# Sliding-window attention with sink keys, then an int8-quantised feed-forward layer

A Trainium2 kernel in raw Bass, and a series of changes to it. Each change is traced through the code, then its result is given.

The kernel normalises 16 batches of 256 tokens, projects them to queries, keys and values as fp16 high and low parts, and runs attention in 64 units `u`, one per batch and key/value head. A unit has 9 steps of 32 queries against 64 keys: 4 sink keys and a 60-key window. TensorE writes scores to banks 2 and 3, VectorE adds the mask and finds the peaks, GpSimd subtracts them, ScalarE takes the exponential, and `p_transpose` and `pv` turn the probabilities into outputs for the projection and the feed-forward part. Most per-unit SBUF buffers have two halves chosen by `u % 2`, and the eight PSUM banks are shared among the phases. The engines are ordered against each other by hand-written semaphores, most of whose counts grow with the unit or the batch.

## The inputs

The reference program's inputs, by name, type and shape:

~~~text
L0_attn_x: float32 [16, 256, 256]
L0_attn_wq: float32 [2048, 256]
L0_attn_wk: float32 [512, 256]
L0_attn_wv: float32 [512, 256]
L0_attn_wo: float32 [256, 2048]
L0_ffn_weight: float32 [256, 256]
L0_ffn_bias: float32 [256]
~~~

## The kernel

This version passes the check below. Parts that the changes do not touch are left out, as marked.

~~~python
from contextlib import ExitStack
import concourse.bass as bass
from concourse import mybir
F32 = mybir.dt.float32
F16 = mybir.dt.float16
BF16 = mybir.dt.bfloat16
I32 = mybir.dt.int32
ALU = mybir.AluOpType
ACT = mybir.ActivationFunctionType
AX = mybir.AxisListType
B, T, D = 16, 256, 256
H, KV, HD = 16, 4, 128
NT = 9
STEP, WIN, KEYS = 28, 32, 64
P_UP = 32768.0
MAGIC = 12582912.0
NU = B * KV
FIRST = 7
CHUNKS = [(0, 8), (8, 9)]
PAIRS = [(0, 0), (0, 1), (1, 0)]
BANK_Q = (0, 1)
BANK_S = (2, 3)
BANK_PT = 2
BANK_F = 3
BANK_O = (4, 5)
BANK_KV = 6
BANK_OUT = 7
KV_TILE = ((0, 0), (1, 0), (1, 1), (0, 1))
def q0_of(s):
    return 0 if s == 0 else STEP * s + 4
def output_pieces(j):
    out = []
    for s in range(NT):
        c0, c1 = max(q0_of(s), 128 * j), min(q0_of(s + 1), 128 * j + 128)
        if c0 < c1:
            out.append((s, c0, c1))
    return out
def build(nc, x_d, wq_d, wk_d, wv_d, wo_d, wf_d, bias_d, mask_d, idh_d, idb_d, idf_d, out_d):
    with ExitStack() as ctx:
        def sb(name, shape, dt):
            return ctx.enter_context(nc.sbuf_tensor(name, shape, dt))
        def sem(name):
            return ctx.enter_context(nc.semaphore(name))
        X = sb("X", [128, 2 * B, D], F32)
# ... lines 45 to 69 left out
        osc = sb("osc", [128, 1], F32)
        ft = sb("ft", [128, 8], F32)
        cst = sb("cst", [128, 4], F32)
        st = sb("st", [128, 2, 2, 6], F32)
        mv = sb("mv", [128, 2, 2, 2], F32)
        rs = sb("rs", [128, 2, 2, 2], F32)
        xn = sb("xn", [128, 2, D], F32)
        xhl = sb("xhl", [128, 2, 2, D], F16)
        xT = sb("xT", [128, 2, 2, 2, T], F16)
        Qs = sb("Qs", [128, 2, 2, NT * 128], F16)
        Kw = sb("Kw", [128, 2, KV, 2, 8, KEYS], F16)
        Vn = sb("Vn", [128, 2, 2, 512], F16)
        VW0 = sb("VW0", [128, 8, 2, 512], F16)
        VW = [VW0[:, :, :, :],
              big[:, :, :].rearrange("p g n -> p (g n)").bitcast(F16).rearrange("p (w l n) -> p w l n", w=8, l=2)]
        Sm = sb("Sm", [128, 2, NT, KEYS], F32)
        mx = sb("mx", [128, 2, NT], F32)
        sm = sb("sm", [128, 2, NT], F32)
        sg = sb("sg", [128, 2, NT], F32)
        rr = sb("rr", [128, 2, NT], F32)
        E = sb("E", [128, 2, NT, KEYS], F32)
        Pn = small[:, :, 0:NT * KEYS].rearrange("p u (s k) -> p u s k", k=KEYS)
        PP = sb("PP", [128, 2, NT, 2, KEYS], F16)
        PT = sb("PT", [128, 2, 1024], F16)
        OT = pool16[:, 0:4096].rearrange("p (u l h t) -> p u l h t", u=2, l=2, h=4)
# ... lines 95 to 104 left out
        kept = nc.dram_tensor("values", (2, T, 2, 512), F16).ap()
        ps = ctx.enter_context(nc.psum_tensor("ps", [128, 8, 512], F32))
        banks = [ps[:, i, :] for i in range(8)]
        def half(i, dt):
            return banks[i].bitcast(dt)
# ... lines 110 to 121 left out
        ft_ps, fm_ps = sem("ft_ps"), sem("fm_ps")
        out_last_ps = [[sem(f"out_last_ps{g}{t}") for t in range(2)] for g in range(KV)]
        ln_h = sem("ln_h")
        k_h, v_h, q_h, expd = sem("k_h"), sem("v_h"), sem("q_h"), sem("expd")
        p_h, o_h = sem("p_h"), sem("o_h")
        f_t = sem("f_t")
        cst_ok, ln_st, ln_xn, xt_ok = sem("cst_ok"), sem("ln_st"), sem("ln_xn"), sem("xt_ok")
        osc_ok, esc_ok = sem("osc_ok"), sem("esc_ok")
        k_l, v_l, q_l = sem("k_l"), sem("v_l"), sem("q_l")
        s_m, s_mx, p_r = sem("s_m"), sem("s_mx"), sem("p_r")
        pt_ok, o_l = sem("pt_ok"), sem("o_l")
        f_x2, f_st, f_xn, f_s, f_xr, f_xq = (sem("f_x2"), sem("f_st"), sem("f_xn"), sem("f_s"),
                                             sem("f_xr"), sem("f_xq"))
        f_y, f_z, wf_s = sem("f_y"), sem("f_z"), sem("wf_s")
        z_ok, ld_z = sem("z_ok"), sem("ld_z")
        ln_rs, ln_l, s_d, p_n, p_l = (sem("ln_rs"), sem("ln_l"), sem("s_d"),
                                            sem("p_n"), sem("p_l"))
        f_d, f_n, f_pk = sem("f_d"), sem("f_n"), sem("f_pk")
        f_rs, f_o, f_xb = sem("f_rs"), sem("f_o"), sem("f_xb")
        TILES = ["k", "v"] + [f"q{g}" for g in range(KV)] + [f"o{g}" for g in range(KV)]
        SCALES = {"q0": 0, "q1": 1, "q2": 2, "q3": 3, "k": 4, "v": 5, "o": 6}
        SUMS_ORDER = ("k", "q0", "v", "q1", "q2", "q3", "o")
        SCALE_OPS = 3
# ... lines 145 to 149 left out
        def w_tile(name):
            if name[0] == "o":
                return wo32[:, int(name[1]), :].rearrange("p (h d) -> p h d", h=4)
            if name[0] == "q":
                return big[:, int(name[1]), :].rearrange("p (k r) -> p k r", k=2)
            return small[:, "kv".index(name), :].rearrange("p (k r) -> p k r", k=2)
        def w_loaded(name):
            return {"k": ld_k, "v": ld_v}.get(name) or (ld_o if name[0] == "o" else ld_q)[int(name[1])]
# ... lines 158 to 166 left out
        def all_sums(name):
            return banks[BANK_OUT if name == "o" else BANK_O[1]][:, SCALES[name]:SCALES[name] + 1]
        x_v = x_d.rearrange("b (t p) d -> b p t d", p=128)
        out_v = out_d.rearrange("b (t p) d -> b p t d", p=128)
        wk_v = wk_d.rearrange("(k p) r -> p k r", p=128)
        wv_v = wv_d.rearrange("(k p) r -> p k r", p=128)
        wq_v = wq_d.rearrange("(k p) (g r) -> g p k r", p=128, g=KV)
        wo_v = wo_d.rearrange("(g h p) d -> g p h d", p=128, g=KV)
        b_v = bass.AP(bias_d.tensor, bias_d.offset, [[0, 128], [1, D]])
        def q_views(p, f):
            src = bass.AP(ps, 512 * BANK_Q[f], [[4096, 128], [256, 2], [STEP, NT], [1, 32]])
            dst = [bass.AP(Qs, ((p * 2 + l) * NT * 128) + 64 * f, [[4 * NT * 128, 128], [32, 2], [128, NT], [1, 32]])
                   for l in range(2)]
            return src, dst
        def k_bank(b, f):
            return BANK_F if (b, f) == (0, 0) else BANK_KV
        def k_views(b, f):
            src = bass.AP(ps, 512 * k_bank(b, f), [[4096, 128], [256, 2], [STEP, 8], [1, KEYS - 4]])
            snk = bass.AP(ps, 512 * k_bank(b, f), [[4096, 128], [256, 2], [0, 8], [1, 4]])
            return src, snk, [Kw[:, b % 2, 2 * f:2 * f + 2, l] for l in range(2)]
        def v_bank(b, t):
            return {(0, 1): BANK_OUT, (1, 1): BANK_F}.get((b, t), BANK_KV)
        def o_bank(u, j):
            return (BANK_Q if u in (NU - 3, NU - 1) else BANK_O)[j]
        def o_view(u, j):
            return banks[o_bank(u, j)][:, :].rearrange("p (h q) -> p h q", h=4), slice(128 * j, 128 * j + 128)
        def out_view(b, t):
            if b == B - 1:
                return banks[(BANK_OUT, BANK_F)[t]][:, 0:256]
            return banks[BANK_OUT][:, t * 256:t * 256 + 256]
        def xq_view(b, t):
            bank = {B - 2: BANK_PT, B - 1: (BANK_KV, BANK_O[0])[t]}.get(b, BANK_F)
            return half(bank, BF16)[:, 0:512].rearrange("p (k t) -> p k t", k=2)[:, :, t * 128:t * 128 + 128]
        def fm_view(b, t):
            bank = {B - 3: BANK_O[0], B - 2: BANK_PT, B - 1: (BANK_KV, BANK_O[0])[t]}.get(b, BANK_F)
            return banks[bank][:, t * 256:t * 256 + 256]
        def pt_bank(u):
            return BANK_KV if u in (NU - 4, NU - 3, NU - 1) else BANK_PT
        def at(lag, t):
            return (t - lag) // KV if t >= lag and (t - lag) % KV == 0 and (t - lag) // KV < B else None
        block = ctx.enter_context(nc.Block())
        @block.sync
        def _(sp):
            def load_x(b):
                sp.dma_start(X[:, 2 * b:2 * b + 2, :], x_v[b]).then_inc(ld_x[b], 16)
            def v_windows(b):
# ... lines 213 to 227 left out
                for i in range(2):
                    for ls, row in ((slice(0, 2), 0), (slice(0, 1), 64)):
# ... lines 230 to 233 left out
                        sp.dma_start(to[row:row + 4], sinks).then_inc(vw[i][p], 16)
                        sp.dma_start(to[row + 4:row + KEYS], keys).then_inc(vw[i][p], 16)
            def store(b):
                p = b % 2
                sp.wait_ge(f_o, 2 * b + 2 if b < B - 3 else B - 3 + b + 1)
                sp.dma_start(out_v[b], yo[:, p]).then_inc(out[p], 16)
            load_x(0)
            sp.dma_start(w_tile("k"), wk_v).then_inc(ld_k, 16)
            sp.dma_start(idh[:, :], idh_d).then_inc(ld_idh, 16)
            sp.dma_start(w_tile("q0"), wq_v[0]).then_inc(ld_q[0], 16)
            sp.dma_start(w_tile("v"), wv_v).then_inc(ld_v, 16)
            load_x(1)
            sp.dma_start(w_tile("q1"), wq_v[1]).then_inc(ld_q[1], 16)
            sp.dma_start(mask[:, :, :], mask_d).then_inc(ld_mask, 16)
            sp.dma_start(w_tile("q2"), wq_v[2]).then_inc(ld_q[2], 16)
            sp.dma_start(w_tile("q3"), wq_v[3]).then_inc(ld_q[3], 16)
# ... lines 250 to 274 left out
        def _(pe):
            def scale_sums(name):
                if name == "k":
                    pe.wait_ge(cst_ok, 3)
                else:
                    pe.wait_ge(w_s[SUMS_ORDER[SUMS_ORDER.index(name) - 1]], 1)
                if name == "o":
                    pe.wait_ge(v_l, 2)
                n = KV if name == "o" else 1
                pe.wait_ge(w_am[name], n)
                for c in range(SCALES[name], SCALES[name] + n):
                    a = pe.matmul(all_sums(name), small_ones[:, :], am[:, c:c + 1], start=(c == SCALES[name]), stop=(c == SCALES[name] + n - 1))
                a.then_inc(w_all[name], 1)
            def x_transpose(b):
                pe.wait_ge(ln_l, b + 1)
                if b:
                    pe.wait_ge(s_m, 2 if b == 1 else 4 * (b - 1))
                v = half(BANK_F, F16).rearrange("p (k l t) -> p k l t", k=2, l=2)
                for k in range(2):
                    for l in range(2):
                        for t in range(2):
                            a = pe.transpose(v[:, k, l, t * 128:t * 128 + 128], xhl[:, t, l, k * 128:k * 128 + 128], idh[:, :])
                a.then_inc(xt_ps, 1)
# ... lines 298 to 314 left out
                    for xl, wl in PAIRS:
                        n += 1
                        a = pe.matmul(banks[v_bank(b, t)][:, :], xT[:, b % 2, k, xl, t * 128:t * 128 + 128], WvT[:, k, wl, :],
                                      start=(n == 1), stop=(n == 6))
                a.then_inc(v_ps, 1)
            def q_fill(u, f):
                b, g = divmod(u, KV)
                if u:
                    pe.wait_ge(q_l, 2 * (u - 1) + f + 1)
                if b == 0:
                    pe.wait_ge(w_l[f"q{g}"], f + 1)
                if f == 0 and g == 0:
                    pe.wait_ge(xt_ok, b + 1)
                if f == 0 and u == 10:
                    pe.wait_ge(wf_s, 14)
                for j in range(2):
                    h = 4 * g + 2 * f + j
                    n = 0
                    for k in range(2):
                        for wl, xl in PAIRS:
                            n += 1
                            a = pe.matmul(banks[BANK_Q[f]][:, j * 256:j * 256 + 256], WqT[:, k, wl, h * 128:h * 128 + 128],
                                          xT[:, b % 2, k, xl, :], start=(n == 1), stop=(n == 6))
                a.then_inc(q_ps, 1)
            def scores(u):
                b, g = divmod(u, KV)
                p = u % 2
                pe.wait_ge(q_l, 2 * u + 2)
                if g in (0, 2):
                    pe.wait_ge(k_l, 2 * b + g // 2 + 1)
                for c, (s0, s1) in enumerate(CHUNKS):
                    if u >= NU - 2:
                        pe.wait_ge(pt_ok, NU - 4)
                        pe.wait_ge(s_m, u)
                        if c == 1 and u == NU - 2:
                            f_free(u - 1)
                    elif c == 0 and u > 1:
                        pe.wait_ge(pt_ok, u - 1)
                    elif u == 1:
                        pe.wait_ge(s_m, 1)
                    if c == 1 and u == 0:
                        pe.wait_ge(k_l, 1)
                    if c == 1 and 0 < u < NU - 2:
                        f_free(u - 1)
                    for s in range(s0, s1):
                        w = max(s - 1, 0)
                        for n, (ql, kl) in enumerate(PAIRS):
                            a = pe.matmul(banks[BANK_S[c]][:, (s - s0) * KEYS:(s - s0 + 1) * KEYS],
                                          Qs[:, p, ql, s * 128:s * 128 + 128], Kw[:, b % 2, g, kl, w, :],
                                          start=(n == 0), stop=(n == 2))
                    a.then_inc(s_ps, 1)
            def f_free(t):
                b, g = divmod(t, KV)
                if t == 1:
                    pe.wait_ge(xt_ok, 2)
                elif t == 2:
                    pe.wait_ge(v_l, 4)
                elif t == 8:
                    pe.wait_ge(wf_s, 13)
                elif g == 3 and b + 2 < B:
                    pe.wait_ge(xt_ok, b + 3)
                elif at(9, t) is not None:
                    pe.wait_ge(f_t, at(9, t) + 1)
                elif at(10, t) is not None and t < NU - 2:
                    pe.wait_ge(f_y, 2 * at(10, t) + 2)
            def kv_fill(t):
                b, g = divmod(t, KV)
                if g == 0:
                    pe.wait_ge(xt_ok, b + 2)
                pe.wait_ge(k_l if g < 2 else v_l, 2 * b + (2, 3, 3, 4)[g])
                kind, n = KV_TILE[g]
                (v_fill if kind else k_fill)(b + 1, n)
            def p_transpose(u):
                p = u % 2
                pe.wait_ge(p_l, u + 1)
                if u == NU - 4:
                    pe.wait_ge(k_l, 2 * B)
                elif u == NU - 3:
                    pe.wait_ge(pt_ok, u)
                elif u == NU - 1:
                    pe.wait_ge(pt_ok, u - 1)
                else:
                    pe.wait_ge(s_m, u + 2)
                v = half(pt_bank(u), F16).rearrange("p (h q) -> p h q", h=4)
                for s in reversed(range(NT)):
                    a = pe.transpose(v[:, :, STEP * s:STEP * s + 32], PP[:, p, s].rearrange("p l k -> p (l k)"), idh[:, :])
                a.then_inc(pt_ps, 1)
            def pv(u, j):
                b, g = divmod(u, KV)
                if j == 0:
                    pe.wait_ge(pt_ok, u + 1)
                    if g == 0 and b < 2:
                        pe.wait_ge(z_ok, 1) if b == 0 else pe.wait_ge(ld_z, 16)
                if g == 0:
                    pe.wait_ge(vw[j][b % 2], 64 * (b // 2 + 1))
                if u == NU - 3:
                    pe.wait_ge(q_l, 2 * (NU - 1) + j + 1)
                elif u > NU - 3:
                    pe.wait_ge(o_l, 2 * u + j - 3)
                    if u == NU - 2 and j == 0:
                        pe.wait_ge(f_y, 2 * (B - 2))
                elif u:
                    pe.wait_ge(o_l, 2 * u + j - 1)
                elif j == 1:
                    pe.wait_ge(w_s["q3"], 1)
                for s, c0, c1 in output_pieces(j):
                    w = max(s - 1, 0)
                    o = banks[o_bank(u, j)][:, :].rearrange("p (h q) -> p h q", h=4)[:, :, c0 - 128 * j:c1 - 128 * j]
                    pt = PT[:, u % 2].rearrange("p (h q) -> p h q", h=4)[:, :, c0:c1]
                    pe.matmul(o, VW[b % 2][:, w, 0, g * 128:g * 128 + 128], pt, start=True, stop=False)
                    a = pe.matmul(o, VW[b % 2][:, w, 1, g * 128:g * 128 + 128], pt, start=False, stop=True)
                a.then_inc(o_ps, 1)
# ... lines 427 to 444 left out
            def out_last(g, t, heads=range(4)):
                u = NU - KV + g
                pe.wait_ge(o_l, 2 * u + t + 1)
                if g == 0:
                    pe.wait_ge(f_x2, B - 1) if t == 0 else pe.wait_ge(s_m, NU)
                for h in heads:
                    for n, (ol, wl) in enumerate(PAIRS):
# ... lines 452 to 456 left out
            def ffn_t(b):
# ... lines 458 to 460 left out
                else:
                    pe.wait_ge(s_m, 4 * b + 10)
                for t in range(2):
                    for k in range(2):
                        a = pe.transpose(xq_view(b, t)[:, k, :], xq[:, t, k * 128:k * 128 + 128], idb[:, :])
                a.then_inc(ft_ps, 1)
            def ffn_mm(b):
# ... lines 468 to 470 left out
                if b < B - 3:
                    pe.wait_ge(s_m, 4 * b + 11)
                elif b == B - 3:
                    pe.wait_ge(o_l, 2 * (NU - 4) + 1)
# ... lines 475 to 487 left out
            def ffn_last_mm(t):
                pe.wait_ge(f_t, B + t)
                for k in range(2):
                    a = pe.matmul(fm_view(B - 1, t), xqT[:, k, t * 128:t * 128 + 128], WfT[:, k, :], start=(k == 0), stop=(k == 1))
                a.then_inc(fm_ps, 1)
            def ffn_weights():
                v = half(BANK_F, BF16)[:, 0:512].rearrange("p (k o) -> p k o", k=2)
                pe.wait_ge(wf_s, 12)
                pe.wait_ge(ld_idb, 16)
                pe.wait_ge(s_m, 9)
                for k in range(2):
                    for t in range(2):
                        a = pe.transpose(v[:, k, t * 128:t * 128 + 128], wfi[:, t, k * 128:k * 128 + 128], idb[:, :])
                a.then_inc(wf_ps, 1)
                pe.wait_ge(q_l, 2 * 9 + 1)
                pe.matmul(banks[0][:, 0:256], ones[:, :], diag[:, :, :].rearrange("p t o -> p (t o)"),
                          start=True, stop=True).then_inc(wf_ps, 1)
            pe.wait_ge(cst_ok, 3)
            scale_sums("k")
            pe.wait_ge(ld_idh, 16)
            x_transpose(0)
            scale_sums("q0")
            scale_sums("v")
            pe.wait_ge(xt_ok, 1)
            k_fill(0, 0)
            scale_sums("q1")
            q_fill(0, 0)
            q_fill(0, 1)
            v_fill(0, 0)
# ... lines 517 to 540 left out
            v_fill(1, 0)
            pe.wait_ge(s_m, 3)
            v_fill(1, 1)
            q_fill(4, 1)
# ... lines 545 to 649 left out
        def _(act):
            def weight_squares(name):
                act.wait_ge(w_loaded(name), 16)
                src, hi, _, _ = w_views(name, None)
                n, c = ("o", SCALES["o"] + int(name[1])) if name[0] == "o" else (name, SCALES[name])
                act.activation(hi, src, ACT.Square, accum_out=am[:, c:c + 1]).then_inc(w_am[n], 1)
            def weight_high(name, js=(0, 1)):
                whole = len(js) == 2
                act.wait_ge(w_s["o" if name[0] == "o" else name], SCALE_OPS)
                src, hi, _, c = w_views(name, None if whole else js[0])
                act.activation(hi, src, ACT.Copy, scale=up[:, c:c + 1]).then_inc(w_h[name], len(js))
            def ln_split(b):
                act.wait_ge(ln_xn, 2 * b + 2)
                if b:
                    act.wait_ge(xt_ps, b)
                act.activation(xhl[:, :, 0, :], xn[:, :, :], ACT.Copy).then_inc(ln_h, 1)
            def k_high(b, f):
                src, snk, dst = k_views(b, f)
                act.wait_ge(k_ps, 2 * b + f + 1)
                act.activation(dst[0][:, :, :, 4:KEYS], src, ACT.Copy)
                act.activation(dst[0][:, :, :, 0:4], snk, ACT.Copy).then_inc(k_h, 1)
            def v_high(b, t):
                act.wait_ge(v_ps, 2 * b + t + 1)
                if b and t == 0:
                    act.wait_ge(vd[(b - 1) % 2], 32 * ((b - 1) // 2 + 1))
                act.activation(Vn[:, t, 0, :], banks[v_bank(b, t)][:, :], ACT.Copy).then_inc(v_h, 1)
            def q_high(u, f):
                src, dst = q_views(u % 2, f)
                act.wait_ge(q_ps, 2 * u + f + 1)
                act.activation(dst[0], src, ACT.Copy).then_inc(q_h, 1)
            def exps(u):
                p = u % 2
                act.wait_ge(s_d, u + 1)
                if u < KV:
                    act.wait_ge(esc_ok, u + 1)
                act.activation(E[:, p], Sm[:, p], ACT.Exp, scale=esc[:, u % KV:u % KV + 1]).then_inc(expd, 1)
            def x_evac(b):
                act.wait_ge(xt_ps, b + 1)
                act.activation(xT[:, b % 2].rearrange("p k l t -> p (k l t)"),
                               half(BANK_F, F16), ACT.Copy).then_inc(xt_ok, 1)
            def pt_evac(u):
                act.wait_ge(pt_ps, u + 1)
                act.activation(PT[:, u % 2], half(pt_bank(u), F16), ACT.Copy).then_inc(pt_ok, 1)
            def ffn_t_evac(b):
                act.wait_ge(ft_ps, b + 1)
                if b:
                    act.wait_ge(fm_ps, b)
                src = bass.AP(ps, 512 * (BANK_PT if b == B - 2 else BANK_F), [[4096, 128], [1, 256]]).bitcast(BF16)
                act.activation(xqT[:, :, :], src.rearrange("p (k t) -> p k t", k=2), ACT.Copy).then_inc(f_t, 1)
            def ffn_last_t_evac(t):
                act.wait_ge(ft_ps, B + t)
                if t == 0:
                    act.wait_ge(fm_ps, B - 1)
                act.activation(xqT[:, :, t * 128:t * 128 + 128], xq_view(B - 1, t), ACT.Copy).then_inc(f_t, 1)
            def ffn_centre():
                act.wait_ge(f_st, 4 * (B - 1))
                for t in range(2):
                    act.activation(xn2[:, t, :], X[:, 2 * (B - 2) + t, :], ACT.Identity, bias=mv2[:, t, 0:1], scale=-1.0).then_inc(f_d, 1)
            def ffn_scaled():
                act.wait_ge(f_rs, 2 * (B - 1))
                act.wait_ge(f_d, 2)
                for t in range(2):
                    act.activation(xr[:, t, :], xn2[:, t, :], ACT.Copy, scale=rs2[:, t, 0:1]).then_inc(f_n, 1)
            def last_centre(t):
                act.wait_ge(f_st, 4 * (B - 1) + 2 * t + 2)
                act.wait_ge(f_n, 2)
                act.activation(xn2[:, t, :], X[:, 2 * (B - 1) + t, :], ACT.Identity, bias=mv2[:, t, 0:1], scale=-1.0).then_inc(f_d, 1)
            def last_scaled(t):
                act.wait_ge(f_rs, 2 * (B + t))
                act.wait_ge(f_d, 3 + t)
                act.wait_ge(f_xq, B - 1)
                act.activation(xr[:, t, :], xn2[:, t, :], ACT.Copy, scale=rs2[:, t, 0:1]).then_inc(f_n, 1)
            def p_high(u):
                p = u % 2
                act.wait_ge(p_n, u + 1)
                if u > 1:
                    act.wait_ge(pt_ps, u - 1)
                act.activation(PP[:, p, :, 0, :], Pn[:, p], ACT.Copy).then_inc(p_h, 1)
            def o_high(u, j):
                src, cols = o_view(u, j)
# ... lines 730 to 735 left out
                elif j == 0 and u > 1:
                    act.wait_ge(out_ps, u - 1)
                act.activation(OT[:, u % 2, 0, :, cols], src, ACT.Copy, scale=1.0 / P_UP).then_inc(o_h, 1)
            weight_squares("k")
            ln_split(0)
# ... lines 741 to 879 left out
        def _(dve):
            def ln_stats(b):
                p = b % 2
                dve.wait_ge(ld_x[b], 16)
                for t in range(2):
                    dve.bn_stats(st[:, p, t, :], X[:, 2 * b + t, :]).then_inc(ln_st, 1)
                    dve.wait_ge(ln_st, 4 * b + 2 * t + 1)
                    dve.bn_aggr(mv[:, p, t, :], st[:, p, t, :]).then_inc(ln_st, 1)
            def ln_norm(b):
                p = b % 2
                dve.wait_ge(ln_rs, 2 * b + 2)
                if b:
                    dve.wait_ge(ln_l, b)
                for t in range(2):
                    dve.tensor_scalar(xn[:, t, :], X[:, 2 * b + t, :], mv[:, p, t, 0:1], rs[:, p, t, 0:1],
                                      ALU.subtract, ALU.mult).then_inc(ln_xn, 1)
            def k_low(b, f):
                src, snk, dst = k_views(b, f)
                dve.wait_ge(k_h, 2 * b + f + 1)
                dve.tensor_tensor(dst[1][:, :, :, 4:KEYS], src, dst[0][:, :, :, 4:KEYS], ALU.subtract)
                dve.tensor_tensor(dst[1][:, :, :, 0:4], snk, dst[0][:, :, :, 0:4], ALU.subtract).then_inc(k_l, 1)
            def v_low(b, t):
                dve.wait_ge(v_h, 2 * b + t + 1)
                dve.tensor_tensor(Vn[:, t, 1, :], banks[v_bank(b, t)][:, :], Vn[:, t, 0, :], ALU.subtract).then_inc(v_l, 1)
            def q_low(u, f):
                src, dst = q_views(u % 2, f)
                dve.wait_ge(q_h, 2 * u + f + 1)
                dve.tensor_tensor(dst[1], src, dst[0], ALU.subtract).then_inc(q_l, 1)
            def s_mask(u):
                p = u % 2
                dve.wait_ge(s_ps, 2 * u + 2)
                if u == 0:
                    dve.wait_ge(ld_mask, 16)
                both = bass.AP(ps, 512 * BANK_S[0], [[4096, 128], [KEYS, NT], [1, KEYS]])
                dve.tensor_tensor(Sm[:, p], both, mask[:, :, :], ALU.add).then_inc(s_m, 1)
            def s_peak(u):
                p = u % 2
                dve.wait_ge(s_m, u + 1)
                dve.tensor_reduce(mx[:, p, :], Sm[:, p], AX.X, ALU.max).then_inc(s_mx, 1)
            def probs(u):
                p = u % 2
                dve.wait_ge(expd, u + 1)
                dve.tensor_reduce(sm[:, p, :], E[:, p], AX.X, ALU.add).then_inc(p_r, 1)
                dve.wait_ge(p_r, 3 * u + 1)
                dve.tensor_scalar(sg[:, p, :], sm[:, p, :], 1e-9, 1.0 / P_UP, ALU.max, ALU.mult).then_inc(p_r, 1)
                dve.wait_ge(p_r, 3 * u + 2)
                dve.reciprocal(rr[:, p, :], sg[:, p, :]).then_inc(p_r, 1)
            def o_low(u, j):
                src, cols = o_view(u, j)
                dve.wait_ge(o_h, 2 * u + j + 1)
                dve.scalar_tensor_tensor(OT[:, u % 2, 1, :, cols], src, 1.0 / P_UP, OT[:, u % 2, 0, :, cols],
                                         ALU.mult, ALU.subtract).then_inc(o_l, 1)
            def ffn_residual(b):
                x2 = X[:, 2 * b:2 * b + 2, :]
# ... lines 934 to 936 left out
                dve.scalar_tensor_tensor(x2, banks[BANK_OUT][:, :].rearrange("p (t d) -> p t d", t=2), osc[:, 0:1],
                                         x2, ALU.mult, ALU.add).then_inc(f_x2, 1)
            def ffn_stats(b):
                dve.wait_ge(f_x2, b + 1)
# ... lines 941 to 944 left out
            def ffn_norm(b):
                dve.wait_ge(f_rs, 2 * b + 2)
                for t in range(2):
                    dve.tensor_scalar(xn2[:, t, :], X[:, 2 * b + t, :], mv2[:, t, 0:1], rs2[:, t, 0:1],
                                      ALU.subtract, ALU.mult).then_inc(f_xn, 1)
            def ffn_peak(b):
                dve.wait_ge(f_xn, 2 * b + 2)
                dve.tensor_reduce(fx[b % 2][:, 0:2], xn2[:, :, :], AX.X, ALU.max, apply_absolute_value=True).then_inc(f_s, 1)
                dve.wait_ge(f_s, 3 * b + 1)
                dve.tensor_scalar(fx[b % 2][:, 2:4], fx[b % 2][:, 0:2], 1.0 / 127.0, 1e-12, ALU.mult, ALU.max).then_inc(f_s, 1)
                dve.wait_ge(f_s, 3 * b + 2)
                dve.reciprocal(fx[b % 2][:, 4:6], fx[b % 2][:, 2:4]).then_inc(f_s, 1)
            def ffn_scale(b):
                dve.wait_ge(f_s, 3 * b + 3)
                for t in range(2):
                    dve.tensor_scalar(xr[:, t, :], xn2[:, t, :], fx[b % 2][:, 4 + t:5 + t], MAGIC, ALU.mult, ALU.add).then_inc(f_xr, 1)
            def ffn_round(b):
                dve.wait_ge(f_xr, 2 * b + 2)
                if b:
                    dve.wait_ge(ft_ps, b)
                dve.tensor_scalar(xq[:, :, :], xr[:, :, :], MAGIC, 127.0, ALU.subtract, ALU.min).then_inc(f_xq, 1)
            def ffn_out(b):
                dve.wait_ge(fm_ps, b + 1)
# ... lines 968 to 972 left out
            def last_residual(t):
                x2 = X[:, 2 * (B - 1) + t, :]
                dve.wait_ge(out_last_ps[KV - 1][t], 1)
                dve.scalar_tensor_tensor(x2, out_view(B - 1, t), osc[:, 0:1], x2, ALU.mult, ALU.add).then_inc(f_x2, 1)
            def last_stats(t):
                dve.wait_ge(f_x2, B + t)
                dve.bn_stats(st2[:, t, :], X[:, 2 * (B - 1) + t, :]).then_inc(f_st, 1)
                dve.wait_ge(f_st, 4 * (B - 1) + 2 * t + 1)
                dve.bn_aggr(mv2[:, t, :], st2[:, t, :]).then_inc(f_st, 1)
            def ffn_turned_peak():
                dve.wait_ge(f_d, 2)
                dve.tensor_reduce(fx[B % 2][:, 0:2], xn2[:, :, :], AX.X, ALU.max, apply_absolute_value=True).then_inc(f_s, 1)
            def ffn_turned_steps():
                f, n = fx[B % 2], 3 * (B - 2)
# ... lines 987 to 993 left out
            def ffn_turned_scale():
                dve.wait_ge(f_s, 3 * (B - 2) + 4)
                dve.wait_ge(f_n, 2)
                for t in range(2):
                    dve.tensor_scalar(xr[:, t, :], xr[:, t, :], fx[B % 2][:, 4 + t:5 + t], MAGIC, ALU.mult, ALU.add).then_inc(f_xr, 1)
            def last_peak(t):
                dve.wait_ge(f_d, 3 + t)
                dve.tensor_reduce(fx[(B - 1) % 2][:, t:t + 1], xn2[:, t, :], AX.X, ALU.max, apply_absolute_value=True).then_inc(f_pk, 1)
# ... lines 1002 to 1010 left out
            def last_scale(t):
                dve.wait_ge(f_s, 3 * (B - 2) + 4 + 3 * (t + 1))
                dve.wait_ge(f_n, 3 + t)
                dve.tensor_scalar(xr[:, t, :], xr[:, t, :], fx[(B - 1) % 2][:, 4 + t:5 + t], MAGIC, ALU.mult, ALU.add).then_inc(f_xr, 1)
            def last_round(t):
                dve.wait_ge(f_xr, 2 * (B - 1) + t + 1)
                dve.wait_ge(ft_ps, B - 1)
                dve.tensor_scalar(xq[:, t, :], xr[:, t, :], MAGIC, 127.0, ALU.subtract, ALU.min).then_inc(f_xq, 1)
            def last_product(t):
                dve.wait_ge(fm_ps, B + t)
                dve.wait_ge(f_xq, B + t)
                dve.scalar_tensor_tensor(xr[:, t, :], fm_view(B - 1, t), fx[(B - 1) % 2][:, 2 + t:3 + t],
                                         wsrow[:, :], ALU.mult, ALU.mult).then_inc(f_y, 1)
            def last_sum(t):
                dve.wait_ge(f_y, 2 * (B - 1) + t + 1)
                dve.wait_ge(f_xb, 3 + t)
                dve.tensor_tensor(yo[:, (B - 1) % 2, t, :], yo[:, (B - 1) % 2, t, :], xr[:, t, :], ALU.subtract).then_inc(f_z, 1)
            def scale(name):
                c = SCALES[name]
# ... lines 1030 to 1033 left out
                dve.wait_ge(w_s[name], 1)
                dve.tensor_scalar(d, d, 2.0 ** 59, 2.0 ** -50, ALU.mult, ALU.max).then_inc(w_s[name], 1)
                dve.wait_ge(w_s[name], 2)
                dve.reciprocal(up[:, c:c + 1], d).then_inc(w_s[name], 1)
            def out_scale():
                dve.wait_ge(w_s["v"], 2)
                dve.wait_ge(w_s["o"], 2)
                dve.tensor_tensor(osc[:, :], dn[:, 5:6], dn[:, 6:7], ALU.mult).then_inc(osc_ok, 1)
            def exp_scale(g):
                dve.wait_ge(w_s[f"q{g}"], 2)
                dve.tensor_scalar(esc[:, g:g + 1], dn[:, g:g + 1], dn[:, 4:5], 1.0 / (HD ** 0.5), ALU.mult, ALU.mult).then_inc(esc_ok, 1)
            def weight_low(name, js=(0, 1)):
                whole = len(js) == 2
                src, hi, lo, c = w_views(name, None if whole else js[0])
                dve.wait_ge(w_h[name], js[-1] + 1)
                dve.scalar_tensor_tensor(lo, src, up[:, c:c + 1], hi, ALU.mult, ALU.subtract).then_inc(w_l[name], len(js))
            def x_evac(b):
                dve.wait_ge(xt_ps, b + 1)
                dve.tensor_copy(xT[:, b % 2].rearrange("p k l t -> p (k l t)"), half(BANK_F, F16)).then_inc(xt_ok, 1)
            def ffn_weight_scale():
                f = ft
                dve.wait_ge(ld_wf, 16)
                dve.tensor_reduce(f[:, 2:4], wf[:, :, :], AX.X, ALU.max, apply_absolute_value=True).then_inc(wf_s, 1)
                dve.wait_ge(wf_s, 1)
                dve.tensor_scalar(f[:, 2:4], f[:, 2:4], 1e-8, None, ALU.max).then_inc(wf_s, 1)
                dve.wait_ge(wf_s, 2)
                dve.tensor_scalar(f[:, 4:6], f[:, 2:4], 1.0 / 127.0, None, ALU.mult).then_inc(wf_s, 1)
                dve.wait_ge(wf_s, 3)
                dve.scalar_tensor_tensor(f[:, 6:8], f[:, 4:6], -128.0, f[:, 2:4], ALU.mult, ALU.add).then_inc(wf_s, 1)
                dve.wait_ge(wf_s, 4)
                dve.tensor_tensor(f[:, 6:8], f[:, 6:8], f[:, 4:6], ALU.add).then_inc(wf_s, 1)
                dve.wait_ge(wf_s, 5)
                dve.scalar_tensor_tensor(f[:, 4:6], f[:, 6:8], 1.0 / 127.0, f[:, 4:6], ALU.mult, ALU.add).then_inc(wf_s, 1)
                dve.wait_ge(wf_s, 6)
                dve.reciprocal(f[:, 6:8], f[:, 4:6]).then_inc(wf_s, 1)
            def ffn_weight_round():
# ... lines 1070 to 1074 left out
                for t in range(2):
                    dve.tensor_scalar(wfr[:, t, :], wf[:, t, :], f[:, 6 + t:7 + t], MAGIC, ALU.mult, ALU.add).then_inc(wf_s, 1)
                dve.wait_ge(wf_s, 11)
                dve.tensor_scalar(wfi[:, :, :], wfr[:, :, :], MAGIC, 127.0, ALU.subtract, ALU.min).then_inc(wf_s, 1)
            def ffn_weights():
                dve.wait_ge(wf_ps, 1)
                dve.tensor_copy(WfT[:, :, :], half(BANK_F, BF16)[:, 0:512].rearrange("p (k o) -> p k o", k=2)).then_inc(wf_s, 1)
                dve.wait_ge(wf_ps, 2)
                dve.tensor_copy(wsrow[:, :], banks[0][:, 0:256]).then_inc(wf_s, 1)
            dve.memset(cst[:, 0:2], 1e-5).then_inc(cst_ok, 1)
            dve.memset(cst[:, 2:4], -0.5).then_inc(cst_ok, 1)
            dve.memset(small_ones[:, :], 2.0 ** -10).then_inc(cst_ok, 1)
            dve.memset(ones[:, :], 1.0).then_inc(cst_ok, 1)
            dve.memset(VW[0][64:128, :, 1, :].bitcast(F32), 0.0).then_inc(z_ok, 1)
            ln_stats(0)
            ln_norm(0)
            scale("k")
            weight_low("k", (0,))
            weight_low("k", (1,))
            x_evac(0)
            scale("q0")
            ln_stats(1)
            exp_scale(0)
# ... lines 1098 to 1263 left out
        def _(pool):
# ... lines 1265 to 1270 left out
            def ln_low(b):
                pool.wait_ge(ln_h, b + 1)
                pool.tensor_tensor(xhl[:, :, 1, :], xn[:, :, :], xhl[:, :, 0, :], ALU.subtract).then_inc(ln_l, 1)
            def f_rstd(b):
                pool.wait_ge(f_st, 4 * b + 4)
                pool.tensor_tensor(rs2[:, :, 1], mv2[:, :, 1], cst[:, 0:2], ALU.add).then_inc(f_rs, 1)
                pool.wait_ge(f_rs, 2 * b + 1)
                pool.tensor_tensor(rs2[:, :, 0], rs2[:, :, 1], cst[:, 2:4], ALU.pow).then_inc(f_rs, 1)
            def s_shift(u):
                p = u % 2
                pool.wait_ge(s_mx, u + 1)
                pool.tensor_tensor(Sm[:, p], Sm[:, p], mx[:, p, :].unsqueeze(2).to_broadcast([128, NT, KEYS]),
                                   ALU.subtract).then_inc(s_d, 1)
# ... lines 1284 to 1292 left out
            def p_low(u):
                p = u % 2
                pool.wait_ge(p_h, u + 1)
                pool.tensor_tensor(PP[:, p, :, 1, :], Pn[:, p], PP[:, p, :, 0, :], ALU.subtract).then_inc(p_l, 1)
            def add_bias(b, to):
                pool.wait_ge(ld_b, 16)
                if b > 1:
                    pool.wait_ge(out[b % 2], 16 * (b // 2))
                return pool.tensor_tensor(yo[:, b % 2], to, brow[:, :].unsqueeze(1).to_broadcast([128, 2, D]), ALU.add)
            def ffn_store(b):
                pool.wait_ge(f_y, 2 * b + 2)
                add_bias(b, y[:, :, :]).then_inc(f_o, 1)
                pool.wait_ge(f_o, 2 * b + 1)
                pool.tensor_tensor(yo[:, b % 2], yo[:, b % 2], X[:, 2 * b:2 * b + 2, :], ALU.add).then_inc(f_o, 1)
            def add_product(b):
                pool.wait_ge(f_xb, b - (B - 3) + 1)
                pool.wait_ge(f_y, 2 * b + 2)
                pool.tensor_tensor(yo[:, b % 2], yo[:, b % 2], y[:, :, :],
                                   ALU.subtract if b == B - 2 else ALU.add).then_inc(f_o, 1)
            def residual_bias(b):
                pool.wait_ge(f_x2, b + 1)
                add_bias(b, X[:, 2 * b:2 * b + 2, :]).then_inc(f_xb, 1)
            def last_bias(t):
                pool.wait_ge(ld_b, 16)
                pool.wait_ge(f_x2, B + t)
                pool.wait_ge(out[(B - 1) % 2], 16 * ((B - 1) // 2))
                pool.tensor_tensor(yo[:, (B - 1) % 2, t, :], X[:, 2 * (B - 1) + t, :], brow[:, :], ALU.add).then_inc(f_xb, 1)
            def last_rstd(t):
                pool.wait_ge(f_st, 4 * (B - 1) + 2 * t + 2)
                pool.wait_ge(f_n, 2)
                pool.tensor_tensor(rs2[:, t:t + 1, 1], mv2[:, t:t + 1, 1], cst[:, 0:1], ALU.add).then_inc(f_rs, 1)
                pool.wait_ge(f_rs, 2 * (B - 1 + t) + 1)
                pool.tensor_tensor(rs2[:, t:t + 1, 0], rs2[:, t:t + 1, 1], cst[:, 2:3], ALU.pow).then_inc(f_rs, 1)
            pool.wait_ge(cst_ok, 3)
            ln_rstd(0)
            ln_low(0)
# ... lines 1329 to 1383 left out
            last_bias(0)
            last_rstd(0)
            last_bias(1)
            last_rstd(1)
            add_product(B - 2)
def constants(np):
    m = np.full((128, NT, KEYS), -1.0e38, np.float32)
    for s in range(NT):
        k0 = STEP * max(s - 1, 0)
        for i in range(32):
            q = STEP * s + i
            keys = list(range(4)) + list(range(k0, k0 + 60))
            for c, k in enumerate(keys):
                if k <= q and (c < 4 or (k >= 4 and k >= q - WIN + 1)):
                    m[i::32, s, c] = 0.0
    eye = np.eye(128, dtype=np.float32)
    return m, eye
_INS = ["L0_attn_x", "L0_attn_wq", "L0_attn_wk", "L0_attn_wv", "L0_attn_wo", "L0_ffn_weight", "L0_ffn_bias"]
def kernel(**inputs):
    import numpy as np
    import concourse.bacc as bacc
    from concourse.bass_utils import run_bass_kernel_spmd as run
    nc = bacc.Bacc("TRN2", target_bir_lowering=False, num_devices=1)
    arrays, args = {}, []
# ... lines 1408 to 1412 left out
    for name, a, dt in given:
        arrays[f"in_{name}"] = a
        args.append(nc.dram_tensor(f"in_{name}", a.shape, dt, kind="ExternalInput").ap())
    args.append(nc.dram_tensor("out_0", (B, T, D), F32, kind="ExternalOutput").ap())
# ... lines 1417 to 1420 left out
~~~

## The check

Each version is built for the chip and then run in the instruction-level simulator with its race detector on. The run must end, and the outputs must be finite and agree with the reference within bounds. A version can fail by a data race (a PSUM bank conflict among them), a semaphore race, a deadlock, NaN or inf, wrong values, a read of memory that it has not written, or a refusal by the build. The simulator fills memory that was never written with NaN and refuses most reads of bytes that still belong to an earlier tile.

## Change 1, to the kernel above

~~~diff
--- before.py
+++ after.py
@@ -16,6 +16,9 @@
 MAGIC = 12582912.0
 NU = B * KV
 FIRST = 7
+STEPS = [*range(1, NT), 0]
+SEEN = 36
+SCORES = (NT - 1) * KEYS + SEEN
 CHUNKS = [(0, 8), (8, 9)]
 PAIRS = [(0, 0), (0, 1), (1, 0)]
 BANK_Q = (0, 1)
@@ -356,11 +359,12 @@
                         pe.wait_ge(k_l, 1)
                     if c == 1 and 0 < u < NU - 2:
                         f_free(u - 1)
-                    for s in range(s0, s1):
-                        w = max(s - 1, 0)
+                    for i in range(s0, s1):
+                        s = STEPS[i]
+                        w, keys = max(s - 1, 0), KEYS if s else SEEN
                         for n, (ql, kl) in enumerate(PAIRS):
-                            a = pe.matmul(banks[BANK_S[c]][:, (s - s0) * KEYS:(s - s0 + 1) * KEYS],
-                                          Qs[:, p, ql, s * 128:s * 128 + 128], Kw[:, b % 2, g, kl, w, :],
+                            a = pe.matmul(banks[BANK_S[c]][:, (i - s0) * KEYS:(i - s0) * KEYS + keys],
+                                          Qs[:, p, ql, s * 128:s * 128 + 128], Kw[:, b % 2, g, kl, w, 0:keys],
                                           start=(n == 0), stop=(n == 2))
                     a.then_inc(s_ps, 1)
             def f_free(t):
@@ -397,7 +401,7 @@
                     pe.wait_ge(s_m, u + 2)
                 v = half(pt_bank(u), F16).rearrange("p (h q) -> p h q", h=4)
                 for s in reversed(range(NT)):
-                    a = pe.transpose(v[:, :, STEP * s:STEP * s + 32], PP[:, p, s].rearrange("p l k -> p (l k)"), idh[:, :])
+                    a = pe.transpose(v[:, :, STEP * s:STEP * s + 32], PP[:, p, STEPS.index(s)].rearrange("p l k -> p (l k)"), idh[:, :])
                 a.then_inc(pt_ps, 1)
             def pv(u, j):
                 b, g = divmod(u, KV)
@@ -910,11 +914,14 @@
                 dve.wait_ge(s_ps, 2 * u + 2)
                 if u == 0:
                     dve.wait_ge(ld_mask, 16)
-                both = bass.AP(ps, 512 * BANK_S[0], [[4096, 128], [KEYS, NT], [1, KEYS]])
-                dve.tensor_tensor(Sm[:, p], both, mask[:, :, :], ALU.add).then_inc(s_m, 1)
+                both = bass.AP(ps, 512 * BANK_S[0], [[4096, 128], [1, SCORES]])
+                dve.tensor_tensor(Sm[:, p].rearrange("p s k -> p (s k)")[:, 0:SCORES], both,
+                                  mask[:, :, :].rearrange("p s k -> p (s k)")[:, 0:SCORES], ALU.add).then_inc(s_m, 1)
             def s_peak(u):
                 p = u % 2
                 dve.wait_ge(s_m, u + 1)
+                if u == 0:
+                    dve.wait_ge(cst_ok, 5)
                 dve.tensor_reduce(mx[:, p, :], Sm[:, p], AX.X, ALU.max).then_inc(s_mx, 1)
             def probs(u):
                 p = u % 2
@@ -1085,6 +1092,7 @@
             dve.memset(cst[:, 2:4], -0.5).then_inc(cst_ok, 1)
             dve.memset(small_ones[:, :], 2.0 ** -10).then_inc(cst_ok, 1)
             dve.memset(ones[:, :], 1.0).then_inc(cst_ok, 1)
+            dve.memset(Sm[:, :, NT - 1, SEEN:KEYS], -1.0e38).then_inc(cst_ok, 1)
             dve.memset(VW[0][64:128, :, 1, :].bitcast(F32), 0.0).then_inc(z_ok, 1)
             ln_stats(0)
             ln_norm(0)
@@ -1395,7 +1403,7 @@
             keys = list(range(4)) + list(range(k0, k0 + 60))
             for c, k in enumerate(keys):
                 if k <= q and (c < 4 or (k >= 4 and k >= q - WIN + 1)):
-                    m[i::32, s, c] = 0.0
+                    m[i::32, STEPS.index(s), c] = 0.0
     eye = np.eye(128, dtype=np.float32)
     return m, eye
 _INS = ["L0_attn_x", "L0_attn_wq", "L0_attn_wk", "L0_attn_wv", "L0_attn_wo", "L0_ffn_weight", "L0_ffn_bias"]
~~~

The change moves step 0 to the last score slot through STEPS, computes only SEEN of its keys, and fills the remaining columns of Sm once by memset. Two things are to be checked: whether columns SEEN:KEYS of the last slot of Sm hold a masking value each time s_peak and exps read them, and whether scores, constants and p_transpose place every step in the same slot.

`SCORES` is 8 * 64 + 36 = 548, so `s_mask` rewrites slots 0 to 7 of `Sm[:, p]` and columns 0 to 35 of slot 8. Columns 36 to 63 come from the memset that raises `cst_ok` to 5, for both values of `p`, and `s_peak` waits for 5 at unit 0, ahead of every later peak. `s_shift` subtracts `mx` from them in place, 32 times per `p`. Every row admits key 0, so `mx` is an ordinary score, and fp32 numbers near 1e38 lie about 1e31 apart. The columns therefore stay at -1.0e38 and `ACT.Exp` turns them into 0. Step 0 ends at query 31, whose own key stands in column 4 + 31 = 35, so no admitted key is cut off.

`scores` takes `s = STEPS[i]` for slot `i`: steps 1 to 8 fill bank 2, step 0 fills 36 columns of bank 3, exactly the 548 that `both` reads. `constants` and `p_transpose` use `STEPS.index(s)`, the inverse of the same list, and the printed stages between them keep the slot order. All three agree on every slot.

Verdict: it passes the check.

Result: the version passed the check.

## Change 2, to the kernel above

~~~diff
--- before.py
+++ after.py
@@ -503,7 +503,11 @@
                 pe.matmul(banks[0][:, 0:256], ones[:, :], diag[:, :, :].rearrange("p t o -> p (t o)"),
                           start=True, stop=True).then_inc(wf_ps, 1)
             pe.wait_ge(cst_ok, 3)
+            for _ in range(13):
+                pe.matmul(banks[BANK_S[0]][:, 0:128], small_ones[:, :], small_ones[:, :], start=True, stop=True)
             scale_sums("k")
+            for _ in range(8):
+                pe.matmul(banks[BANK_S[0]][:, 0:128], small_ones[:, :], small_ones[:, :], start=True, stop=True)
             pe.wait_ge(ld_idh, 16)
             x_transpose(0)
             scale_sums("q0")
~~~

The change adds 13 matmuls of small_ones by itself into bank BANK_S[0] before scale_sums("k") and 8 more after it. Two things are to be checked: whether small_ones is completely written before the first added matmul reads it, and whether no instruction depends on what bank BANK_S[0] holds between the added matmuls and the first scores that overwrite it.

Three memsets on the Vector queue raise `cst_ok` before `ones` does: `cst[:, 0:2]`, `cst[:, 2:4]` and `small_ones[:, :]`. That queue is in order, so a count of 3 means that the whole of `small_ones` is written. `pe.wait_ge(cst_ok, 3)` stands directly above the first added loop, and all 21 matmuls come after it.

`BANK_S[0]` is bank 2. `scale_sums("k")` accumulates in `banks[BANK_O[1]]`, bank 5, and `x_transpose(0)` writes `BANK_F`, bank 3, so the added `start=True` clears no open group of theirs. The first reader of bank 2 is `s_mask(0)`, which waits for `s_ps` 2. Before that, `scores(0)` covers all 512 columns with eight groups of 64, each beginning with `start=(n == 0)`, which overwrites.

The Trainium skill, "TensorE: Matmul & The Clock Gate", states that matmuls start and complete in program order, so the added writes land before those of `scores(0)`. They carry no `then_inc`, and every semaphore count stays as it was.

Verdict: it passes the check.

Result: the version passed the check.

## Change 3, on top of change 1

~~~diff
--- before.py
+++ after.py
@@ -401,7 +401,7 @@
                     pe.wait_ge(s_m, u + 2)
                 v = half(pt_bank(u), F16).rearrange("p (h q) -> p h q", h=4)
                 for s in reversed(range(NT)):
-                    a = pe.transpose(v[:, :, STEP * s:STEP * s + 32], PP[:, p, STEPS.index(s)].rearrange("p l k -> p (l k)"), idh[:, :])
+                    a = pe.transpose(v[:, :, STEP * s:STEP * s + 32], PP[:, p, s].rearrange("p l k -> p (l k)"), idh[:, :])
                 a.then_inc(pt_ps, 1)
             def pv(u, j):
                 b, g = divmod(u, KV)
@@ -507,7 +507,11 @@
                 pe.matmul(banks[0][:, 0:256], ones[:, :], diag[:, :, :].rearrange("p t o -> p (t o)"),
                           start=True, stop=True).then_inc(wf_ps, 1)
             pe.wait_ge(cst_ok, 3)
+            for _ in range(13):
+                pe.matmul(banks[BANK_S[0]][:, 0:128], small_ones[:, :], small_ones[:, :], start=True, stop=True)
             scale_sums("k")
+            for _ in range(8):
+                pe.matmul(banks[BANK_S[0]][:, 0:128], small_ones[:, :], small_ones[:, :], start=True, stop=True)
             pe.wait_ge(ld_idh, 16)
             x_transpose(0)
             scale_sums("q0")
~~~

The change makes p_transpose index PP by s instead of STEPS.index(s), and adds 21 matmuls of small_ones into bank BANK_S[0] around scale_sums("k"). Two things are to be checked: whether the added matmuls leave nothing in bank BANK_S[0] that a later reader takes for scores, and whether the slot of PP that p_transpose reads for s holds the probabilities of step s.

The 21 added matmuls write columns 0 to 127 of bank 2 behind `pe.wait_ge(cst_ok, 3)`, with `small_ones` written. `scale_sums("k")` uses bank 5 and `x_transpose(0)` bank 3. `scores(0)` later overwrites all 512 columns of bank 2, each group with `start=(n == 0)`, before `s_mask(0)` passes `s_ps` 2. Nothing of the added products is read as a score.

`scores` puts step `STEPS[i]` into slot `i`, and `Sm`, `E`, `Pn` and `PP` keep that order: slot 0 holds step 1, slot 7 holds step 8, slot 8 holds step 0. `p_transpose` now reads `PP[:, p, s]` and writes columns `STEP * s` onward. Columns 0 to 31, written last by `s = 0`, therefore receive the rows of queries 28 to 59.

Query 0 may see key 0 alone, but it gets the weights of query 28, which spread over keys 0 to 28. For `s` from 1 to 7, `pv` multiplies the probabilities of step s + 1 by window s - 1. For `s = 8` it applies step 0's weights to window 7. Every read is of written, finite data, so the outputs are simply wrong.

Verdict: it gives wrong values.

Result: the version gave wrong values.

~~~text
output 0 (16, 256, 256): relative error 7.018e-01 (under 2e-2 is asked for); farthest at (0, 0, 0): 205.05142211914062 for 78.7755355834961
~~~

## Change 4, on top of change 1

~~~diff
--- before.py
+++ after.py
@@ -507,7 +507,11 @@
                 pe.matmul(banks[0][:, 0:256], ones[:, :], diag[:, :, :].rearrange("p t o -> p (t o)"),
                           start=True, stop=True).then_inc(wf_ps, 1)
             pe.wait_ge(cst_ok, 3)
+            for _ in range(13):
+                pe.matmul(banks[BANK_S[0]][:, 0:128], small_ones[:, :], small_ones[:, :], start=True, stop=True)
             scale_sums("k")
+            for _ in range(8):
+                pe.matmul(banks[BANK_S[0]][:, 0:128], small_ones[:, :], small_ones[:, :], start=True, stop=True)
             pe.wait_ge(ld_idh, 16)
             x_transpose(0)
             scale_sums("q0")
@@ -1403,7 +1407,7 @@
             keys = list(range(4)) + list(range(k0, k0 + 60))
             for c, k in enumerate(keys):
                 if k <= q and (c < 4 or (k >= 4 and k >= q - WIN + 1)):
-                    m[i::32, STEPS.index(s), c] = 0.0
+                    m[i::32, s, c] = 0.0
     eye = np.eye(128, dtype=np.float32)
     return m, eye
 _INS = ["L0_attn_x", "L0_attn_wq", "L0_attn_wk", "L0_attn_wv", "L0_attn_wo", "L0_ffn_weight", "L0_ffn_bias"]
~~~

The change makes constants index the mask by s instead of STEPS.index(s), and adds 21 matmuls of small_ones into bank BANK_S[0] around scale_sums("k"). Two things are to be checked: whether each slot of mask describes the step whose scores s_mask adds it to, and whether bank BANK_S[0] is free for the added matmuls until scores first writes it.

`scores` writes step `STEPS[i]` into slot `i`, so slot 0 carries step 1 and slot 8 carries step 0. `constants` now fills `m[i::32, s, c]`, so slot 8 of `mask` describes step 8. `s_mask` adds the two flat, column by column.

In step 8 row i stands for query 224 + i, with window keys from 196. The condition `k <= q and (c < 4 or (k >= 4 and k >= q - WIN + 1))` admits columns 0 to 3 and columns 4 + max(0, i - 3) to 32 + i. Applied to step 0, row 0 admits columns 0 to 32 of the 36 that are read: keys 0 to 28, with keys 0 to 3 counted twice. Query 0 should see key 0 only, so its softmax takes in future keys. In slot 0, step 1 is masked as if its queries were 0 to 31, and loses the newer keys of its window.

Bank 2 is in order: the added matmuls follow `cst_ok` 3, and `scores(0)` overwrites all 512 columns before `s_mask(0)` reads. The mask alone makes the outputs wrong, from query 0 on.

Verdict: it gives wrong values.

Result: the version gave wrong values.

~~~text
output 0 (16, 256, 256): relative error 3.750e-01 (under 2e-2 is asked for); farthest at (0, 0, 0): 196.0943145751953 for 78.7755355834961
~~~

## Change 5, on top of change 1

~~~diff
--- before.py
+++ after.py
@@ -361,7 +361,7 @@
                         f_free(u - 1)
                     for i in range(s0, s1):
                         s = STEPS[i]
-                        w, keys = max(s - 1, 0), KEYS if s else SEEN
+                        w, keys = max(s - 1, 0), KEYS if s else FIRST
                         for n, (ql, kl) in enumerate(PAIRS):
                             a = pe.matmul(banks[BANK_S[c]][:, (i - s0) * KEYS:(i - s0) * KEYS + keys],
                                           Qs[:, p, ql, s * 128:s * 128 + 128], Kw[:, b % 2, g, kl, w, 0:keys],
@@ -507,7 +507,11 @@
                 pe.matmul(banks[0][:, 0:256], ones[:, :], diag[:, :, :].rearrange("p t o -> p (t o)"),
                           start=True, stop=True).then_inc(wf_ps, 1)
             pe.wait_ge(cst_ok, 3)
+            for _ in range(13):
+                pe.matmul(banks[BANK_S[0]][:, 0:128], small_ones[:, :], small_ones[:, :], start=True, stop=True)
             scale_sums("k")
+            for _ in range(8):
+                pe.matmul(banks[BANK_S[0]][:, 0:128], small_ones[:, :], small_ones[:, :], start=True, stop=True)
             pe.wait_ge(ld_idh, 16)
             x_transpose(0)
             scale_sums("q0")
~~~

The change narrows step 0's score matmuls from SEEN to FIRST key columns, and adds 21 matmuls of small_ones into bank BANK_S[0] around scale_sums("k"). Two things are to be checked: whether bank BANK_S[0] carries no live data when the added matmuls write it, and whether every step 0 column that s_mask reads and mask admits is written by the same unit's scores.

The 21 added matmuls write bank 2 behind `pe.wait_ge(cst_ok, 3)`. `scale_sums("k")` works in bank 5 and `x_transpose(0)` in bank 3. `scores(0)` covers all 512 columns of bank 2 with fresh groups before `s_mask(0)` reads them, so no live data is lost there.

Step 0 has slot 8, which is bank 3 from column 0. With `FIRST` = 7 its matmuls write columns 0 to 6, while `both` still spans `SCORES` = 548 columns, that is 512 of bank 2 and columns 0 to 35 of bank 3. Columns 7 to 35 are not written by the unit's scores. The Trainium skill, "PSUM — Partial Sum Buffer", states that bytes a matmul does not write keep their old data, even when its start flag clears the bits.

`mask` does not hide them: a query q from 4 to 31 admits columns 8 to 4 + q, for keys 4 to q. All its window scores are leftovers of `BANK_F`'s other users, which hold keys, values and transposes at various times. Queries 0 to 3 admit only sink columns and are unharmed; queries 4 to 31 get wrong weights.

Verdict: it gives wrong values.

Result: the version gave wrong values.

~~~text
output 0 (16, 256, 256): relative error 1.780e-01 (under 2e-2 is asked for); farthest at (2, 22, 183): 24.40926742553711 for -18.69322395324707
~~~
